# A change to a kernel

A Trainium2 kernel in Tile. Each change is traced through the code before it is run; then its result is given, and at the end why.

## The inputs

From the reference program:

~~~python
kernel_name = 'mk_conv_preact_d2_conv_nchw512_8a238e'
~~~

The reference program's inputs, by name, type and shape:

~~~text
x: float32 [8, 512, 32, 32]
L0_conv_cv1_w: float32 [512, 512, 1, 1]
L0_conv_cv1_bn: float32 [4, 512]
L0_conv_cv2_w: float32 [512, 1024, 1, 1]
L0_conv_cv2_bn: float32 [4, 512]
L0_conv_m_cv1_w: float32 [2, 256, 256, 3, 3]
L0_conv_m_cv1_bn: float32 [2, 4, 256]
L0_conv_m_qkv_w: float32 [2, 768, 256, 1, 1]
L0_conv_m_rw: float32 [2, 1, 4, 64, 1, 32]
L0_conv_m_rh: float32 [2, 1, 4, 64, 32, 1]
L0_conv_m_cv2_w: float32 [2, 256, 256, 1, 1]
L0_conv_m_cv2_bn: float32 [2, 4, 256]
L1_conv_conv: float32 [512, 512, 1, 1]
L1_conv_S: float32 [512, 16]
L1_conv_T: float32 [512, 16]
~~~

## The kernel

This version passes the check below. Parts that the changes do not touch are left out, as marked.

~~~python
from contextlib import ExitStack
import concourse.bass as bass
import concourse.tile as tile
from concourse import mybir
from concourse.bass import ts
from concourse.masks import make_identity
from concourse._compat import with_exitstack
F32 = mybir.dt.float32
F32R = mybir.dt.float32r
BF16 = mybir.dt.bfloat16
AF = mybir.ActivationFunctionType
ALU = mybir.AluOpType
AX = mybir.AxisListType
PSUM = bass.MemoryType.PSUM
DRAM = bass.MemoryType.DRAM
P = 128
NB = 8
CT = 4
IT = 2
F = 32
HW = F * F
HALF = 512
NBLK = 2
HD = 64
NG = 16
QB = 256
NJ = HW // P
WT = F // 4
PT = 6
POINTS = (1, 2, 3, 4, 0, 5)
# ... lines 31 to 38 stand in the diff
    const = ctx.enter_context(tc.tile_pool(name="const", bufs=1))
    pool = ctx.enter_context(tc.tile_pool(name="pool", bufs=1))
    small = ctx.enter_context(tc.tile_pool(name="small", bufs=2))
    dram = ctx.enter_context(tc.tile_pool(name="dram", bufs=1, space=DRAM))
    ps_a = ctx.enter_context(tc.tile_pool(name="ps_a", bufs=2, space=PSUM))
    ps_t = ctx.enter_context(tc.tile_pool(name="ps_t", bufs=2, space=PSUM))
    ps_o = ctx.enter_context(tc.tile_pool(name="ps_o", bufs=2, space=PSUM))
    def mid(name, shape=(P, HW), dt=F32):
        return pool.tile(list(shape), dt, tag="mid", bufs=N_MID, name=name)
    def ld(name, shape=(P, HW)):
        return pool.tile(list(shape), F32, tag="ld", bufs=N_LD, name=name)
    def half_parts(name):
        return pool.tile([P, 2, HALF], F32R, tag="cv", bufs=N_CV, name=name)
    def half_tile(name):
        return pool.tile([P, HALF], F32, tag="t", bufs=N_T, name=name)
    def acc_tile(name):
        return ps_a.tile([P, 2, HALF], F32, tag="acc", name=name)
    def bank(name):
        return ps_t.tile([P, HALF], F32, tag="bank", name=name)
    def whole(ps):
        return ps.rearrange("p h n -> p (h n)")
    def rows(ap):
# ... lines 61 to 71 stand in the diff
        h, l = mid(f"{name}_h", dt=F32R), mid(f"{name}_l", dt=F32R)
# ... lines 73 to 81 stand in the diff
            t = ld(f"x_{n}_{k}")
            nc.sync.dma_start(out=t, in_=x[n, ts(k, P), :])
            tiles.append(t)
        return tiles
    xs0 = load_x(0)
    bn_sb = const.tile([P, 4, BN_ALL], F32, name="bn_sb")
# ... lines 88 to 91 left out
    rw_sb = const.tile([P, NBLK, IT, F], F32, name="rw_sb")
    rh_sb = const.tile([P, NBLK, IT, F], F32, name="rh_sb")
    nc.scalar.dma_start(out=rw_sb, in_=rw)
    nc.scalar.dma_start(out=rh_sb, in_=rh)
    ident = const.tile([P, P], F32, name="ident")
    make_identity(nc, ident)
    mhalf = const.tile([P, BN_ALL], F32, name="mhalf")
    nc.gpsimd.memset(mhalf, -0.5)
    gmat = const.tile([P, P], F32, name="gmat")
    nc.gpsimd.memset(gmat, 1.0 / 16.0)
    g3 = gmat.rearrange("p (g e) -> p g e", e=16)
    nc.gpsimd.affine_select(out=g3, in_=g3, pattern=[[-16, 8], [0, 16]], compare_op=ALU.is_ge, fill=0.0, base=0, channel_multiplier=1)
    nc.gpsimd.affine_select(out=g3, in_=g3, pattern=[[16, 8], [0, 16]], compare_op=ALU.is_ge, fill=0.0, base=15, channel_multiplier=-1)
    bn_s = const.tile([P, BN_ALL], F32, name="bn_s")
    bn_b = const.tile([P, BN_ALL], F32, name="bn_b")
    nc.vector.tensor_scalar_add(bn_b, bn_sb[:, 3], 1e-3)
    nc.gpsimd.tensor_tensor(bn_s, bn_b, mhalf, ALU.pow)
    nc.vector.tensor_tensor(bn_s, bn_s, bn_sb[:, 0], ALU.mult)
    nc.vector.tensor_tensor(bn_b, bn_sb[:, 2], bn_s, ALU.mult)
# ... lines 111 to 179 stand in the diff
            ps = bank(f"gm_{self.name}")
            nc.tensor.matmul(ps[:, :CT], gmat, self.mv[:, :, 0], start=True, stop=True)
            gm = small.tile([P, CT], F32, tag="gm", name=f"gms_{self.name}")
            nc.vector.tensor_copy(gm, ps[:, :CT])
            d = small.tile([P, CT], F32, tag="gd", name=f"gd_{self.name}")
# ... lines 185 to 194 stand in the diff
            nc.vector.scalar_tensor_tensor(self.off, gm, -1.0, self.rstd, ALU.mult, ALU.mult)
        def apply(self, k, h):
            name = f"xn_{self.name}_{k}_{h}"
            t, p = half_tile(name), half_parts(f"{name}_p")
            nc.gpsimd.tensor_scalar(
                t, self.tiles[k][:, ts(h, HALF)], self.rstd[:, k : k + 1], self.off[:, k : k + 1], ALU.mult, ALU.add
# ... lines 201 to 221 stand in the diff
            y4 = yr.rearrange("p r (t k) -> p r t k", k=4)
            nc.vector.scalar_tensor_tensor(ab, y4[:, :, :, 0:2], -3.0, d[:, :, :, 1:3], ALU.mult, ALU.add)
            b, a = ab[:, :, :, 0], ab[:, :, :, 1]
            d0, e, cc, g = (d[:, :, :, k] for k in range(4))
            for half in range(2):
                v = mid(f"v_{name}_{c}_{half}", (P, 3, F, WT))
                if half == 0:
                    nc.vector.tensor_tensor(v[:, 0], a, b, ALU.add)
                    nc.vector.tensor_tensor(v[:, 1], a, b, ALU.subtract)
                    nc.vector.scalar_tensor_tensor(v[:, 2], e, 2.0, cc, ALU.mult, ALU.add)
                else:
                    nc.vector.scalar_tensor_tensor(v[:, 0], e, -2.0, cc, ALU.mult, ALU.add)
                    nc.vector.scalar_tensor_tensor(v[:, 1], d0, -4.0, cc, ALU.mult, ALU.add)
                    nc.vector.scalar_tensor_tensor(v[:, 2], e, -4.0, g, ALU.mult, ALU.add)
                f[c][half] = v.rearrange("p j r t -> p j (r t)")
        for half in range(2):
            for c in range(IT):
                h, l = (mid(f"v{s}_{name}_{c}_{half}", (P, 3, RP), F32R) for s in "hl")
                for t in (h, l):
                    edge = t.rearrange("p j (r t) -> p j r t", t=WT)[:, :, 0 : F + 2 : F + 1]
                    nc.gpsimd.memset(edge.bitcast(F32), 0.0)
                src, inner = f[c][half], slice(WT, WT + F * WT)
                rounded(h[:, :, inner], src, "p")
                rest(l[:, :, inner], src, h[:, :, inner], "v")
# ... lines 246 to 252 stand in the diff
            a4 = whole(acc).rearrange("p (j n) -> p j n", n=QB)
            l2 = last.rearrange("p (j n) -> p j n", n=QB)
            for j in range(PT):
# ... lines 256 to 269 stand in the diff
            nc.scalar.copy(cp, a4[:, 1:4:2])
# ... lines 271 to 282 stand in the diff
            zf = mid(f"z_{name}_{co}")
# ... lines 284 to 476 stand in the diff
        for j in range(2):
            nc.sync.dma_start(out=weffs[j], in_=conv[:, 2 * j : 2 * j + 2])
        scr = mid("scr", (P, 8, 2 * CT, NG))
        gi = scr[:, 0]
        gi_i = scr[:, 7].bitcast(mybir.dt.int32)
        nc.gpsimd.iota(gi_i, pattern=[[0, 2 * CT], [1, NG]], base=-NG, channel_multiplier=0)
# ... lines 483 to 485 left out
        cols = small.tile([P, 4, 2 * CT], F32, tag="cols", bufs=1, name="cols")
        top, rsum, gain, idx = (cols[:, j] for j in range(4))
        def wide(v):
            return v.unsqueeze(2).to_broadcast(full)
        e, oh, lower = scr[:, 1], scr[:, 2], scr[:, 3]
        nc.vector.tensor_reduce(top, sc, AX.X, ALU.max)
        nc.vector.tensor_tensor(e, sc, wide(top), ALU.subtract)
        nc.scalar.activation(e, e, AF.Exp)
        nc.vector.tensor_reduce(rsum, e, AX.X, ALU.add)
        nc.vector.reciprocal(rsum, rsum)
        nc.vector.tensor_tensor(e, e, wide(rsum), ALU.mult)
        nc.vector.tensor_reduce(gain, e, AX.X, ALU.max)
        nc.vector.tensor_tensor(oh, e, wide(gain), ALU.is_equal)
        nc.vector.tensor_tensor(oh, oh, gi, ALU.mult)
        nc.vector.tensor_reduce(idx, oh, AX.X, ALU.min)
        nc.vector.tensor_tensor(oh, gi, wide(idx), ALU.is_equal)
        nc.vector.tensor_tensor(lower, gi, wide(idx), ALU.is_gt)
        oht = mid("oht", (NG, 2, HALF))
        for a in range(2):
            ps = bank(f"oht_{a}")
# ... lines 506 to 519 left out
        for k in range(CT):
            ps = bank(f"rank_{k}")
            terms = [(ones, lower[:, CT + c]) for c in range(CT)] + [(ones, oh[:, CT + c]) for c in range(k)]
# ... lines 523 to 529 left out
        ps = bank("rkt")
# ... lines 531 to 536 left out
        nc.gpsimd.iota(io_i, pattern=[[1, HALF]], base=0, channel_multiplier=0)
        nc.vector.tensor_copy(io[:, 0], io_i)
        pi = small.tile([P, CT], F32, tag="pi", bufs=1, name="pi")
        pi_i = small.tile([P, CT], mybir.dt.int32, tag="pi_i", bufs=1, name="pi_i")
        nc.gpsimd.iota(pi_i, pattern=[[P, CT]], base=0, channel_multiplier=1)
        nc.vector.tensor_copy(pi, pi_i)
        pts = [mid(f"pt_{k}", (P, 2, HALF)) for k in range(2)]
        pt = [pts[k // 2][:, k % 2] for k in range(CT)]
        for k in range(CT):
            nc.vector.tensor_scalar(pt[k], row, pi[:, k : k + 1], None, ALU.is_equal)
        for m in range(CT):
            ps = bank(f"r2_{m}")
            for k in range(CT):
                nc.tensor.matmul(ps[:, :1], pt[k][:, ts(m, P)], rank[:, 0, k : k + 1], start=(k == 0), stop=(k == CT - 1))
            nc.vector.tensor_copy(rank[:, 1, m : m + 1], ps[:, :1])
        wp = [mid(f"wp_{k}", (P, 2, HALF), F32R) for k in range(CT)]
        for k in range(CT):
            split(wp[k], weff[k])
        perms = [mid(f"perm_{k}", (P, 2, HALF), F32R) for k in range(2)]
# ... lines 556 to 558 left out
        for i in range(CT):
            ps = bank(f"w2_{i}")
            for k in range(CT):
                for j in range(2):
                    nc.tensor.matmul(
                        ps, wp[k][:, j, ts(i, P)], perm[k], start=(k + j == 0), stop=(k == CT - 1 and j == 1)
# ... lines 565 to 622 stand in the diff
def kernel(**inputs):
    import numpy as np
    import concourse.bacc as bacc
    from concourse.bass_utils import run_bass_kernel_spmd
    a = {k: np.asarray(v) for k, v in inputs.items()}
    def tiled(w):
        w = w.reshape(*w.shape[:-2], -1, P, w.shape[-1])
        return np.swapaxes(w, -3, -2)
    def units(w):
        o, i = w.shape
# ... lines 633 to 637 left out
    def by_inputs(w):
        o, i = w.shape
        return list(w.T.reshape(i // 256, 2, P, o).transpose(0, 2, 1, 3))
    win = by_inputs(a["L0_conv_cv1_w"][:, :, 0, 0]) + by_inputs(a["L0_conv_cv2_w"][:, :, 0, 0])
    for i in range(NBLK):
        qkv = a["L0_conv_m_qkv_w"][i, :, :, 0, 0]
        uq = units(qkv[:512])
        win.append(np.stack([uq[0], uq[2], uq[1], uq[3]], 1))
        wv = qkv[512:].T.reshape(IT, P, 256).transpose(1, 0, 2).reshape(P, 512)
        um = units(a["L0_conv_m_cv2_w"][i, :, :, 0, 0]).transpose(1, 0, 2, 3).reshape(P, 512)
        win.append(np.concatenate([wv, um], 1))
    win = np.stack([w.reshape(P, 1024) for w in win])
    w3 = a["L0_conv_m_cv1_w"].reshape(NBLK, IT, P, IT, P, 3, 3)
    taps = w3.transpose(0, 1, 5, 4, 6, 3, 2).reshape(NBLK, IT, 3, P, 3, 256)
# ... lines 652 to 664 left out
    for name, v in arrays.items():
        v = np.ascontiguousarray(v)
        given[f"in_{name}"] = v
        args.append(nc.dram_tensor(f"in_{name}", v.shape, mybir.dt.from_np(v.dtype), kind="ExternalInput").ap())
    args.append(nc.dram_tensor("out_0", (NB, 512, HW), F32, kind="ExternalOutput").ap())
# ... lines 670 to 673 left out
~~~

## The check

Each version is built for the chip and then run in the instruction-level simulator with its race detector on. The run must end, and the outputs must be finite and agree with the reference within bounds. A version can fail by a data race, a semaphore race, a deadlock, NaN or inf, wrong values, a read of memory that it has not written, or a refusal by the build. The simulator fills memory that was never written with NaN and refuses most reads of bytes that still belong to an earlier tile. Tile gives a tile its slot at its first write; tiles of one tag take their slots in the order in which the code first writes them, while other ready work may be reordered; a deadlock over slots is found when the kernel is built.

## Change 1, to the kernel above

~~~diff
--- before.py
+++ after.py
@@ -31,8 +31,9 @@
 RP = (F + 2) * WT
 BN_CV1, BN_CV2, BN_M1, BN_M2, BN_ALL = 0, 4, 8, 12, 16
 W_CV1, W_CV2, W_BLK = 0, 2, 6
-N_M1 = 9
-N_MID, N_LD, N_W, N_Y, N_CV, N_T = 26, 4, 4, 4, 6, 3
+UNITS = 4
+N_M1 = PT * 3 * IT // UNITS
+N_MID, N_LD, N_W, N_Y, N_CV, N_T = 26, 4, 8, 4, 5, 3
 @with_exitstack
 def conv_preact_kernel(ctx: ExitStack, tc: tile.TileContext, x, win, taps, bn, rw, rh, conv, s_in, t_in, out):
     nc = tc.nc
@@ -61,11 +62,10 @@
         return ap.rearrange("p (r c) -> p r c", c=F)
     def rounded(dst, src, eng):
         if eng == "v":
-            nc.vector.tensor_copy(dst, src)
-        elif eng == "p":
-            nc.gpsimd.tensor_scalar(dst, src, 1.0, 1.0, ALU.mult, ALU.mult)
-        else:
-            nc.scalar.copy(dst, src)
+            return nc.vector.tensor_copy(dst, src)
+        if eng == "p":
+            return nc.gpsimd.tensor_scalar(dst, src, 1.0, 1.0, ALU.mult, ALU.mult)
+        return nc.scalar.copy(dst, src)
     def rest(dst, src, h, eng):
         (nc.vector if eng == "v" else nc.gpsimd).tensor_tensor(dst, src, h, ALU.subtract)
     def parts(name, src, hi="v", lo="v"):
@@ -73,9 +73,13 @@
         rounded(h, src, hi)
         rest(l, src, h, lo)
         return h, l
-    def split(p, src, hi="v", lo="v"):
-        rounded(p[:, 0], src, hi)
+    def split(p, src, hi="v", lo="v", pin=False):
+        ins = rounded(p[:, 0], src, hi)
+        if pin:
+            pinned(ins)
         rest(p[:, 1], src, p[:, 0], lo)
+    def pinned(ins):
+        tc.keep_in_program_order(ins)
     def load_x(n):
         tiles = []
         for k in range(CT):
@@ -111,69 +115,67 @@
     nc.vector.tensor_tensor(bn_b, bn_sb[:, 1], bn_b, ALU.subtract)
     def bn_silu(dst, src, col):
         nc.scalar.activation(dst, src, AF.Silu, bias=bn_b[:, col : col + 1], scale=bn_s[:, col : col + 1])
-    class Chunk:
-        def __init__(self, name):
+    store = nc.scalar.dma_start
+    class Weights:
+        def __init__(self, name, chunks):
             self.name, self.uses = name, 0
-            self.d = dram.tile([P, 2, 1024], F32, name=f"wd_{name}")
-        def put(self, src, at=0, hi="a", lo="v"):
-            n = src.shape[-1]
-            h, l = mid(f"ph_{self.name}_{at}", (P, n), F32R), mid(f"pl_{self.name}_{at}", (P, n), F32R)
-            rounded(h, src, hi)
-            rest(l, src, h, lo)
-            nc.sync.dma_start(out=self.d[:, 0, at : at + n], in_=h.bitcast(F32))
-            nc.sync.dma_start(out=self.d[:, 1, at : at + n], in_=l.bitcast(F32))
-        def get(self):
+            self.d = dram.tile([P, 2, chunks * UNITS * P], F32, name=f"wd_{name}")
+        def get(self, chunk):
             self.uses += 1
-            t = pool.tile([P, 2, 1024], F32R, tag="w", bufs=N_W, name=f"w_{self.name}_{self.uses}")
-            nc.sync.dma_start(out=t.bitcast(F32), in_=self.d)
+            t = pool.tile([P, 2, HALF], F32R, tag="w", bufs=N_W, name=f"w_{self.name}_{self.uses}")
+            nc.sync.dma_start(out=t.bitcast(F32), in_=self.d[:, :, ts(chunk, HALF)])
             return t
     def unit(chunk, u, m=P):
         return chunk[:, 0, u * P : u * P + m], chunk[:, 1, u * P : u * P + m]
-    chunks = {}
-    def plain_weights(first, count, lo="v"):
-        for i in range(first, first + count):
-            t = mid(f"win_{i}")
-            nc.sync.dma_start(out=t, in_=win[i])
-            chunks[i] = Chunk(f"c{i}")
-            chunks[i].put(t, lo=lo)
-    m1 = [[Chunk(f"m1_{i}_{j}") for j in range(N_M1)] for i in range(NBLK)]
+    def plain_weights(name, first, count, room):
+        res = Weights(name, 2 * count)
+        tiles = [room(f"win_{name}_{i}") for i in range(count)]
+        for i, t in enumerate(tiles):
+            nc.sync.dma_start(out=t, in_=win[first + i])
+        for i, t in enumerate(tiles):
+            for h in range(2):
+                p = half_parts(f"pw_{name}_{i}_{h}")
+                split(p, t[:, ts(h, HALF)], hi="a")
+                store(out=res.d[:, :, ts(2 * i + h, HALF)], in_=p.bitcast(F32))
+        return res
+    m1 = [[Weights(f"m1_{i}_{co}", N_M1) for co in range(IT)] for i in range(NBLK)]
     def conv3_weights(i):
         e, v = nc.gpsimd, nc.vector
-        for co in range(IT):
-            for dy in range(3):
-                name = f"{i}_{co}_{dy}"
-                w = mid(f"tap_{name}", (P, 3, 256))
-                nc.sync.dma_start(out=w, in_=taps[i, co, dy])
-                u = mid(f"u_{name}", (P, 4, 256))
-                s = mid(f"us_{name}", (P, 4, 256))
-                h, l, hl = (mid(f"m1{j}_{name}", (P, 4, 256), F32R) for j in range(3))
-                e.tensor_tensor(s[:, 0], w[:, 0], w[:, 2], ALU.add)
-                v.scalar_tensor_tensor(s[:, 1], w[:, 0], 0.25, w[:, 2], ALU.mult, ALU.add)
-                v.tensor_tensor(u[:, 0], s[:, 0], w[:, 1], ALU.add)
-                v.tensor_tensor(u[:, 1], s[:, 0], w[:, 1], ALU.subtract)
-                v.scalar_tensor_tensor(u[:, 2], w[:, 1], 0.5, s[:, 1], ALU.mult, ALU.add)
-                v.scalar_tensor_tensor(u[:, 3], w[:, 1], -0.5, s[:, 1], ALU.mult, ALU.add)
-                v.tensor_scalar(s[:, 0:2], u[:, 0:2], -1.0 / 6.0, None, ALU.mult)
-                v.tensor_scalar(s[:, 2:4], u[:, 2:4], 1.0 / 6.0, None, ALU.mult)
-                e.tensor_scalar(u[:, 0], w[:, 0], 0.25, 1.0, ALU.mult, ALU.mult)
-                nc.scalar.copy(h, s)
-                nc.scalar.copy(hl[:, 0], u[:, 0])
-                nc.scalar.copy(hl[:, 1], w[:, 2])
-                v.tensor_tensor(l, s, h, ALU.subtract)
-                e.tensor_tensor(hl[:, 2], u[:, 0], hl[:, 0], ALU.subtract)
-                e.tensor_tensor(hl[:, 3], w[:, 2], hl[:, 1], ALU.subtract)
-                for p in range(PT):
-                    c, at = divmod(((co * PT + p) * 3 + dy) * 256, 1024)
-                    for j, t in enumerate((h, l)):
-                        src = t[:, p] if p < 4 else hl[:, p - 4 + 2 * j]
-                        nc.sync.dma_start(out=m1[i][c].d[:, j, at : at + 256], in_=src.bitcast(F32))
+        pieces = [(co, dy) for co in range(IT) for dy in range(3)]
+        ws = [mid(f"tap_{i}_{co}_{dy}", (P, 3, 256)) for co, dy in pieces]
+        for (co, dy), w in zip(pieces, ws):
+            nc.sync.dma_start(out=w, in_=taps[i, co, dy])
+        for (co, dy), w in zip(pieces, ws):
+            name = f"{i}_{co}_{dy}"
+            u = mid(f"u_{name}", (P, 4, 256))
+            s = mid(f"us_{name}", (P, 4, 256))
+            h, l, hl = (mid(f"m1{j}_{name}", (P, 4, 256), F32R) for j in range(3))
+            e.tensor_tensor(s[:, 0], w[:, 0], w[:, 2], ALU.add)
+            v.scalar_tensor_tensor(s[:, 1], w[:, 0], 0.25, w[:, 2], ALU.mult, ALU.add)
+            v.tensor_tensor(u[:, 0], s[:, 0], w[:, 1], ALU.add)
+            v.tensor_tensor(u[:, 1], s[:, 0], w[:, 1], ALU.subtract)
+            v.scalar_tensor_tensor(u[:, 2], w[:, 1], 0.5, s[:, 1], ALU.mult, ALU.add)
+            v.scalar_tensor_tensor(u[:, 3], w[:, 1], -0.5, s[:, 1], ALU.mult, ALU.add)
+            v.tensor_scalar(s[:, 0:2], u[:, 0:2], -1.0 / 6.0, None, ALU.mult)
+            v.tensor_scalar(s[:, 2:4], u[:, 2:4], 1.0 / 6.0, None, ALU.mult)
+            e.tensor_scalar(u[:, 0], w[:, 0], 0.25, 1.0, ALU.mult, ALU.mult)
+            nc.scalar.copy(h, s)
+            nc.scalar.copy(hl[:, 0], u[:, 0])
+            nc.scalar.copy(hl[:, 1], w[:, 2])
+            v.tensor_tensor(l, s, h, ALU.subtract)
+            e.tensor_tensor(hl[:, 2], u[:, 0], hl[:, 0], ALU.subtract)
+            e.tensor_tensor(hl[:, 3], w[:, 2], hl[:, 1], ALU.subtract)
+            dst = m1[i][co].d.rearrange("q s (p y m) -> q s p y m", p=PT, y=3)
+            for j, t in enumerate((h, l)):
+                store(out=dst[:, j, 0:4, dy], in_=t.bitcast(F32))
+                store(out=dst[:, j, 4:6, dy], in_=hl[:, 2 * j : 2 * j + 2].bitcast(F32))
     class GroupNorm:
         def __init__(self, name, tiles):
             self.name, self.tiles = name, tiles
             self.mv = small.tile([P, CT, 2], F32, tag="mv", name=f"mv_{name}")
             self.st = small.tile([P, CT, 2, 6], F32, tag="st", name=f"st_{name}")
         def stats(self, k, h):
-            nc.vector.bn_stats(self.st[:, k, h], self.tiles[k][:, ts(h, HALF)])
+            pinned(nc.vector.bn_stats(self.st[:, k, h], self.tiles[k][:, ts(h, HALF)]))
             if h == 1:
                 nc.vector.bn_aggr(self.mv[:, k], self.st[:, k].rearrange("p h s -> p (h s)"))
         def finish(self):
@@ -185,10 +187,9 @@
             nc.vector.tensor_tensor(d, self.mv[:, :, 0], gm, ALU.subtract)
             nc.vector.tensor_tensor(d, d, d, ALU.mult)
             nc.vector.tensor_tensor(d, d, self.mv[:, :, 1], ALU.add)
-            ps = bank(f"gv_{self.name}")
-            nc.tensor.matmul(ps[:, :CT], gmat, d, start=True, stop=True)
+            nc.tensor.matmul(ps[:, CT : 2 * CT], gmat, d, start=True, stop=True)
             v = small.tile([P, CT], F32, tag="gv", name=f"gvs_{self.name}")
-            nc.vector.tensor_scalar_add(v, ps[:, :CT], 1e-5)
+            nc.vector.tensor_scalar_add(v, ps[:, CT : 2 * CT], 1e-5)
             self.rstd = small.tile([P, CT], F32, tag="gr", name=f"gr_{self.name}")
             nc.gpsimd.tensor_tensor(self.rstd, v, mhalf[:, :CT], ALU.pow)
             self.off = small.tile([P, CT], F32, tag="go", name=f"go_{self.name}")
@@ -201,21 +202,22 @@
             )
             split(p, t, hi="a")
             return p
-    def accumulate(ps, terms, halves=(0, 1)):
+    def accumulate(ps, terms, h):
         for n, ((wh, wl), (xh, xl)) in enumerate(terms):
             for j, (w, v) in enumerate(((wh, xh), (wh, xl), (wl, xh))):
-                for h in halves:
-                    nc.tensor.matmul(
-                        ps[:, h], w, v[:, ts(h, HALF)], start=(n + j == 0), stop=(n == len(terms) - 1 and j == 2)
-                    )
-    def transformed(name, y):
+                nc.tensor.matmul(
+                    ps, w, v[:, ts(h, HALF)], start=(n + j == 0), stop=(n == len(terms) - 1 and j == 2)
+                )
+    def transformed(name, y, pin=False):
         res = [[None, None] for _ in range(IT)]
         f = [[None, None] for _ in range(IT)]
         for c in range(IT):
             yr = rows(y[c])
             d = mid(f"d_{name}_{c}", (P, F, WT, 4))
             df = d.rearrange("p r t k -> p r (t k)")
-            nc.vector.tensor_tensor(df[:, :, 1:31], yr[:, :, 2:32], yr[:, :, 0:30], ALU.subtract)
+            ins = nc.vector.tensor_tensor(df[:, :, 1:31], yr[:, :, 2:32], yr[:, :, 0:30], ALU.subtract)
+            if pin and c == 0:
+                pinned(ins)
             nc.gpsimd.tensor_scalar(df[:, :, 0:1], yr[:, :, 1:2], 1.0, 1.0, ALU.mult, ALU.mult)
             nc.gpsimd.tensor_scalar(df[:, :, 31:32], yr[:, :, 30:31], -1.0, 1.0, ALU.mult, ALU.mult)
             ab = mid(f"ab_{name}_{c}", (P, F, WT, 2))
@@ -246,7 +248,7 @@
                 res[c][half] = (h, l)
         return res
     def conv3(name, i, v):
-        ws, z = {}, []
+        w, z = None, []
         for co in range(IT):
             acc = acc_tile(f"m1_{name}_{co}")
             last = bank(f"m1b_{name}_{co}")
@@ -256,14 +258,14 @@
                 dst = a4[:, j] if j < 4 else l2[:, j - 4]
                 for dy in range(3):
                     for c in range(IT):
-                        u = ((co * PT + j) * 3 + dy) * IT + c
-                        if u // 8 not in ws:
-                            ws[u // 8] = m1[i][u // 8].get()
-                        wh, wl = unit(ws[u // 8], u % 8)
+                        u = (j * 3 + dy) * IT + c
+                        if u % UNITS == 0:
+                            w = m1[i][co].get(u // UNITS)
+                        wh, wl = unit(w, u % UNITS)
                         vh, vl = v[c][j // 3]
-                        for n, (w, m) in enumerate(((wh, vh), (wh, vl), (wl, vh))):
+                        for n, (a, m) in enumerate(((wh, vh), (wh, vl), (wl, vh))):
                             nc.tensor.matmul(
-                                dst, w, m[:, j % 3, dy * WT : dy * WT + QB],
+                                dst, a, m[:, j % 3, dy * WT : dy * WT + QB],
                                 start=(dy + c + n == 0), stop=(dy == 2 and c == IT - 1 and n == 2),
                             )
             cp = mid(f"cp_{name}_{co}", (P, 2, QB))
@@ -271,12 +273,12 @@
             st = mid(f"st_{name}_{co}", (P, 2, 2, QB))
             nc.vector.tensor_tensor(st[:, 0], a4[:, 0:4:2], cp, ALU.add)
             nc.vector.tensor_tensor(st[:, 1], a4[:, 0:4:2], cp, ALU.subtract)
-            s, u, t, w = st[:, 0, 0], st[:, 0, 1], st[:, 1, 0], st[:, 1, 1]
+            s, u, t, r = st[:, 0, 0], st[:, 0, 1], st[:, 1, 0], st[:, 1, 1]
             zp = mid(f"zp_{name}_{co}", (P, QB, 4))
             tm = mid(f"tm_{name}_{co}", (P, 2, QB))
             nc.vector.tensor_tensor(tm[:, 0], l2[:, 0], s, ALU.add)
-            nc.vector.scalar_tensor_tensor(tm[:, 1], w, 8.0, t, ALU.mult, ALU.add)
-            nc.vector.scalar_tensor_tensor(zp[:, :, 1], w, 2.0, t, ALU.mult, ALU.add)
+            nc.vector.scalar_tensor_tensor(tm[:, 1], r, 8.0, t, ALU.mult, ALU.add)
+            nc.vector.scalar_tensor_tensor(zp[:, :, 1], r, 2.0, t, ALU.mult, ALU.add)
             nc.vector.scalar_tensor_tensor(zp[:, :, 2], u, 4.0, s, ALU.mult, ALU.add)
             nc.vector.tensor_tensor(zp[:, :, 0], tm[:, 0], u, ALU.add)
             nc.vector.tensor_tensor(zp[:, :, 3], l2[:, 1], tm[:, 1], ALU.add)
@@ -284,193 +286,237 @@
             bn_silu(zf, zp.rearrange("p n k -> p (n k)"), BN_M1 + IT * i + co)
             z.append(parts(f"z_{name}_{co}", zf))
         return z
-    def projections(name, i, z):
-        wq = chunks[W_BLK + 2 * i].get()
-        wv = chunks[W_BLK + 2 * i + 1].get()
-        lo, hi = slice(0, HD), slice(HD, P)
-        qk = []
-        for hp in range(IT):
-            kf = mid(f"kf_{name}_{hp}")
-            nc.gpsimd.tensor_tensor(
-                rows(kf),
-                rw_sb[:, i, hp].unsqueeze(1).to_broadcast([P, F, F]),
-                rh_sb[:, i, hp].unsqueeze(2).to_broadcast([P, F, F]),
-                ALU.add,
-            )
-            ps = acc_tile(f"q_{name}_{hp}")
-            accumulate(ps, [(unit(wq, 4 * hp + c), z[c]) for c in range(IT)])
-            q = [mid(f"q_{name}_{hp}_{h}", dt=F32R) for h in range(2)]
-            pf = whole(ps)
-            nc.scalar.mul(q[0][lo], pf[lo], HD**-0.5)
-            nc.scalar.mul(q[1][hi], pf[hi], HD**-0.5)
-            nc.vector.scalar_tensor_tensor(q[0][hi], pf[lo], HD**-0.5, q[0][lo], ALU.mult, ALU.subtract)
-            nc.vector.scalar_tensor_tensor(q[1][lo], pf[hi], HD**-0.5, q[1][hi], ALU.mult, ALU.subtract)
-            ps = acc_tile(f"k_{name}_{hp}")
-            accumulate(ps, [(unit(wq, 4 * hp + 2 + c), z[c]) for c in range(IT)])
-            nc.vector.tensor_tensor(kf, whole(ps), kf, ALU.add)
-            kh = mid(f"kh_{name}_{hp}", dt=F32R)
-            rounded(kh, kf, "v")
-            kx = [mid(f"kx_{name}_{hp}_{h}", dt=F32R) for h in range(2)]
-            rest(kx[0][lo], kf[lo], kh[lo], "v")
-            rest(kx[1][hi], kf[hi], kh[hi], "v")
-            nc.vector.tensor_copy(kx[0][hi], kh[lo])
-            nc.scalar.copy(kx[1][lo], kh[hi])
-            qk.append((q, kh, kx))
-        vt = []
-        for j4 in range(2):
-            ps = acc_tile(f"v_{name}_{j4}")
-            for j in range(4):
-                dst = ps[:, j // 2, ts(j % 2, 256)]
+    lo, hi = slice(0, HD), slice(HD, P)
+    def keys_sum(name, i, z, hp, w):
+        kf = mid(f"kf_{name}_{hp}")
+        nc.gpsimd.tensor_tensor(
+            rows(kf),
+            rw_sb[:, i, hp].unsqueeze(1).to_broadcast([P, F, F]),
+            rh_sb[:, i, hp].unsqueeze(2).to_broadcast([P, F, F]),
+            ALU.add,
+        )
+        ps = acc_tile(f"k_{name}_{hp}")
+        for h in range(2):
+            accumulate(ps[:, h], [(unit(w, 2 + c), z[c]) for c in range(IT)], h)
+        nc.vector.tensor_tensor(kf, whole(ps), kf, ALU.add)
+        return kf
+    def keys_parts(name, kf, low):
+        kh = mid(f"kh_{name}", dt=F32R)
+        rounded(kh, kf, "v")
+        kx = [mid(f"kx_{name}_{h}", dt=F32R) for h in range(2)]
+        rest(kx[0][lo], kf[lo], kh[lo], low)
+        rest(kx[1][hi], kf[hi], kh[hi], "p")
+        return kh, kx
+    def keys_moved(kh, kx):
+        nc.vector.tensor_copy(kx[0][hi], kh[lo])
+        nc.scalar.copy(kx[1][lo], kh[hi])
+    def queries(name, z, hp, w):
+        ps = acc_tile(f"q_{name}_{hp}")
+        for h in range(2):
+            accumulate(ps[:, h], [(unit(w, c), z[c]) for c in range(IT)], h)
+        return whole(ps)
+    def queries_parts(name, ps, h):
+        q = mid(f"q_{name}_{h}", dt=F32R)
+        a, b = ((lo, hi), (hi, lo))[h]
+        nc.scalar.mul(q[a], ps[a], HD**-0.5)
+        nc.vector.scalar_tensor_tensor(q[b], ps[a], HD**-0.5, q[a], ALU.mult, ALU.subtract)
+        return q
+    def values(name, z, w, j4):
+        vt = mid(f"vt_{name}_{j4}", (P, 4, 256))
+        for j2 in range(2):
+            if j4 == 0:
+                ps = bank(f"v_{name}_{j4}_{j2}")
+            else:
+                ps = ps_o.tile([P, HALF], F32, tag="po", name=f"v_{name}_{j4}_{j2}")
+            for j in range(2):
                 n = 0
                 for c in range(IT):
-                    wh, wl = unit(wv, 2 * c, 256)
-                    zh, zl = (t[:, ts(4 * j4 + j, P)] for t in z[c])
+                    wh, wl = unit(w, 2 * c, 256)
+                    zh, zl = (t[:, ts(4 * j4 + 2 * j2 + j, P)] for t in z[c])
                     for a, b in ((zh, wh), (zh, wl), (zl, wh)):
-                        nc.tensor.matmul(dst, a, b, start=(n == 0), stop=(n == 5))
+                        nc.tensor.matmul(ps[:, ts(j, 256)], a, b, start=(n == 0), stop=(n == 5))
                         n += 1
-            t = mid(f"vt_{name}_{j4}", (P, 4, 256))
-            (nc.vector.tensor_copy if j4 == 0 else nc.scalar.copy)(t.rearrange("p j c -> p (j c)"), whole(ps))
-            vt.append(t)
-        return qk, vt, wv
-    def logits(name, qk, it):
-        q, kh, kx = qk
-        es = []
-        den = small.tile([P, 2], F32, tag="den", bufs=4, name=f"den_{name}")
-        for h in range(2):
+            nc.scalar.copy(vt[:, 2 * j2 : 2 * j2 + 2].rearrange("p j c -> p (j c)"), ps)
+        return vt
+    def projected(name, i, z, also):
+        w = qkw[i].get(0)
+        kf = keys_sum(name, i, z, 0, w)
+        kh, kx = keys_parts(f"{name}_0", kf, "v")
+        keys_moved(kh, kx)
+        ps = queries(name, z, 0, w)
+        qks = [[[queries_parts(f"{name}_0", ps, h) for h in range(2)], kh, kx]]
+        wv = vmw[i].get(0)
+        vt = [values(name, z, wv, 0)]
+        also[1] = lambda: vt.append(values(name, z, wv, 1))
+        later = []
+        def step2():
+            later.append(qkw[i].get(1))
+            later.append(keys_sum(name, i, z, 1, later[0]))
+        def step3():
+            qks.append([[], *keys_parts(f"{name}_1", later[1], "p")])
+        def step4():
+            keys_moved(*qks[1][1:])
+        def step5():
+            later.append(queries(name, z, 1, later[0]))
+            qks[1][0].append(queries_parts(f"{name}_1", later[2], 0))
+            qks[1][0].append(queries_parts(f"{name}_1", later[2], 1))
+        also.update({2: step2, 3: step3, 4: step4, 5: step5})
+        return qks, vt
+    def attention(name, qks, vt, also):
+        todo, res = [], []
+        def logits(t, h):
+            hp, it = divmod(t, NJ)
+            q, kh, kx = qks[hp]
             r = slice(HD * h, HD * h + HD)
-            ps = acc_tile(f"lg_{name}_{h}")
+            ps = acc_tile(f"lg_{name}_{t}_{h}")
             for jh in range(2):
                 nc.tensor.matmul(ps[:, jh], q[h][:, ts(it, P)], kx[h][:, ts(jh, HALF)], start=True, stop=False)
             for jh in range(2):
                 nc.tensor.matmul(ps[:, jh], q[h][r, ts(it, P)], kh[r, ts(jh, HALF)], start=False, stop=True)
-            nmax = small.tile([P, 1], F32, tag="nmax", bufs=4, name=f"nm_{name}_{h}")
+            nmax = small.tile([P, 1], F32, tag="nmax", bufs=4, name=f"nm_{name}_{t}_{h}")
             nc.vector.tensor_reduce(nmax, whole(ps), AX.X, ALU.max, negate=True)
-            e = mid(f"e_{name}_{h}")
-            nc.scalar.activation(e, whole(ps), AF.Exp, bias=nmax, accum_out=den[:, h : h + 1])
-            es.append(e)
-        rden = small.tile([P, 2], F32, tag="rden", bufs=4, name=f"rden_{name}")
-        nc.vector.reciprocal(rden, den)
-        rd = small.tile([P, 2, HD], F32, tag="rd", bufs=3, name=f"rd_{name}")
-        nc.gpsimd.tensor_scalar(rd, rden.unsqueeze(2).to_broadcast([P, 2, HD]), 1.0, 1.0, ALU.mult, ALU.mult)
-        return es, rd
-    def attention(name, qks, vt):
-        state, res = {}, []
-        def finish(hp, it, es, rd):
-            iq, i2 = divmod(it, QB // P)
-            u = f"{name}_{hp}_{iq}"
-            if it == 0:
+            e = mid(f"e_{name}_{t}_{h}")
+            nc.scalar.activation(e, whole(ps), AF.Exp, bias=nmax, accum_out=state["den"][:, h : h + 1])
+            return e
+        def transposes(t, h, g, e, et):
+            pt = bank(f"pt_{name}_{t}_{h}_{g}").rearrange("p (j i) -> p j i", i=P)
+            for j in range(4):
+                nc.tensor.transpose(pt[:, j], e[:, ts(4 * g + j, P)], ident)
+            dst = et[h][g][:, :, ts(t % 2, P)]
+            if g == 0:
+                nc.scalar.copy(dst, pt)
+            else:
+                nc.vector.tensor_copy(dst, pt)
+        def sums(t, j, et, po):
+            for h in range(2):
+                c0 = P * (t // NJ) + HD * h
+                nc.tensor.matmul(
+                    po[HD * h : HD * h + HD, 0], vt[j // 4][:, j % 4, c0 : c0 + HD], et[h][j // 4][:, j % 4],
+                    start=(j == 0), stop=(j == NJ - 1),
+                )
+            if j < NJ - 1:
+                return
+            hp, it = divmod(t, NJ)
+            if it == 1:
                 res.append([mid(f"o{s}_{name}_{hp}", dt=F32R) for s in "hl"])
-            if i2 == 0:
-                state["et"] = [[mid(f"et_{u}_{h}_{g}", (P, 4, QB)) for g in range(2)] for h in range(2)]
-                state["po"] = ps_o.tile([P, 2, QB], F32, tag="po", name=f"po_{u}")
-            et, po = state["et"], state["po"]
+            rb = small.tile([P, QB], F32, tag="rb", name=f"rb_{name}_{t}")
+            nc.scalar.copy(rb, po[:, 1])
+            o = small.tile([P, QB], F32, tag="o", name=f"o_{name}_{t}")
+            nc.vector.tensor_tensor(o, po[:, 0], rb, ALU.mult)
+            oh, ol = (r[:, ts(it // 2, QB)] for r in res[hp])
+            soon = "v" if t == IT * NJ - 1 else "p"
+            rounded(oh, o, soon)
+            rest(ol, o, oh, soon)
+        def some_sums(count):
+            for _ in range(min(count, len(todo))):
+                sums(*todo.pop(0))
+        state, before, et, po = {}, None, None, None
+        for t in range(IT * NJ + 1):
+            es = []
+            if t < IT * NJ and t in also:
+                also[t]()
+            if t < IT * NJ:
+                state["den"] = small.tile([P, 2], F32, tag="den", bufs=4, name=f"den_{name}_{t}")
+            if before and t % 2:
+                et = [[mid(f"et_{name}_{t}_{h}_{g}", (P, 4, QB)) for g in range(2)] for h in range(2)]
+                po = ps_o.tile([P, 2, QB], F32, tag="po", name=f"po_{name}_{t}")
             for h in range(2):
+                if t < IT * NJ:
+                    es.append(logits(t, h))
                 for g in range(2):
-                    pt = bank(f"pt_{u}_{i2}_{h}_{g}").rearrange("p (j i) -> p j i", i=P)
-                    for j in range(4):
-                        nc.tensor.transpose(pt[:, j], es[h][:, ts(4 * g + j, P)], ident)
-                    dst = et[h][g][:, :, ts(i2, P)]
-                    if g == 0:
-                        nc.vector.tensor_copy(dst, pt)
-                    else:
-                        nc.scalar.copy(dst, pt)
-            nc.tensor.transpose(po[:, 1, ts(i2, P)], rd.rearrange("p h d -> p (h d)"), ident)
-            if i2 < QB // P - 1:
-                return
-            for j in range(NJ):
-                for h in range(2):
-                    c0 = P * hp + HD * h
-                    nc.tensor.matmul(
-                        po[HD * h : HD * h + HD, 0], vt[j // 4][:, j % 4, c0 : c0 + HD], et[h][j // 4][:, j % 4],
-                        start=(j == 0), stop=(j == NJ - 1),
-                    )
-            rb = small.tile([P, QB], F32, tag="rb", name=f"rb_{u}")
-            nc.scalar.copy(rb, po[:, 1])
-            o = small.tile([P, QB], F32, tag="o", name=f"o_{u}")
-            nc.vector.tensor_tensor(o, po[:, 0], rb, ALU.mult)
-            oh, ol = (t[:, ts(iq, QB)] for t in res[hp])
-            rounded(oh, o, "p")
-            rest(ol, o, oh, "p")
-        before = None
-        for hp in range(IT):
-            for it in range(NJ):
-                got = logits(f"{name}_{hp}_{it}", qks[hp], it)
-                if before:
-                    finish(*before)
-                before = (hp, it, *got)
-        finish(*before)
+                    if before:
+                        transposes(t - 1, h, g, before[0][h], et)
+                    some_sums(1)
+            if before:
+                nc.tensor.transpose(po[:, 1, ts((t - 1) % 2, P)], before[1].rearrange("p h d -> p (h d)"), ident)
+                if t % 2 == 0:
+                    todo += [(t - 1, j, et, po) for j in range(NJ)]
+            if t < IT * NJ:
+                rden = small.tile([P, 2], F32, tag="rden", bufs=4, name=f"rden_{name}_{t}")
+                nc.vector.reciprocal(rden, state["den"])
+                rd = small.tile([P, 2, HD], F32, tag="rd", bufs=3, name=f"rd_{name}_{t}")
+                nc.gpsimd.tensor_scalar(
+                    rd, rden.unsqueeze(2).to_broadcast([P, 2, HD]), 1.0, 1.0, ALU.mult, ALU.mult
+                )
+                before = (es, rd)
+        if IT * NJ in also:
+            also[IT * NJ]()
+        some_sums(NJ)
         return res
-    def block_end(n, wv, o, y):
-        ps = [acc_tile(f"m2_{n}_0_{co}") for co in range(IT)]
+    def block_end(name, i, o, put):
+        w = vmw[i].get(1)
+        ps = {}
         for h in range(2):
             for co in range(IT):
-                accumulate(ps[co], [(unit(wv, 4 + IT * co + c), o[c]) for c in range(IT)], halves=(h,))
-        res = y_tiles(f"y2_{n}")
-        for co in range(IT):
-            t = mid(f"m2s_{n}_0_{co}")
-            bn_silu(t, whole(ps[co]), BN_M2 + co)
-            nc.vector.tensor_tensor(res[co], y[co], t, ALU.add)
-        return res
-    def outer(name, ws, moving, count, h):
+                if h == 1:
+                    t = ps_o.tile([P, HALF], F32, tag="po", name=f"m2_{name}_{co}_{h}")
+                else:
+                    t = bank(f"m2_{name}_{co}_{h}")
+                accumulate(t, [(unit(w, IT * co + c), o[c]) for c in range(IT)], h)
+                ps[co, h] = t
+        for h in range(2):
+            for co in range(IT):
+                t = mid(f"m2s_{name}_{co}_{h}", (P, HALF))
+                bn_silu(t, ps[co, h], BN_M2 + IT * i + co)
+                put(t, co, h)
+    def outer(name, w, moving, order, h):
         ps = [acc_tile(f"{name}_{h}_{j}") for j in range(2)]
-        w = None
-        for k in range(count):
-            if k % 2 == 0:
-                w = ws[k // 2].get()
+        for n, k in enumerate(order):
+            wk = w.get(k)
             p = moving(k, h)
             for co in range(CT):
-                wh, wl = unit(w, 4 * (k % 2) + co)
+                wh, wl = unit(wk, co)
                 for j, (a, b) in enumerate(((wh, p[:, 0]), (wh, p[:, 1]), (wl, p[:, 0]))):
-                    nc.tensor.matmul(
-                        ps[co // 2][:, co % 2], a, b, start=(k + j == 0), stop=(k == count - 1 and j == 2)
+                    ins = nc.tensor.matmul(
+                        ps[co // 2][:, co % 2], a, b, start=(n + j == 0), stop=(n == len(order) - 1 and j == 2)
                     )
+                    if n + co + j == 0:
+                        pinned(ins)
         return [ps[co // 2][:, co % 2] for co in range(CT)]
     spilled = {}
-    def spill(p, n, k, h):
-        d = dram.tile([P, 2, HALF], F32, tag=f"sp{k}{h}", bufs=2, name=f"sp_{n}_{k}_{h}")
-        nc.sync.dma_start(out=d, in_=p.bitcast(F32))
+    def spill(t, n, k, h):
+        d = dram.tile([P, HALF], F32, tag=f"sp{k}{h}", bufs=2, name=f"sp_{n}_{k}_{h}")
+        store(out=d, in_=t)
         spilled[n, k, h] = d
     def conv1(n, gn, y1, h):
-        ps = outer(f"cv1_{n}", [chunks[W_CV1 + j] for j in range(2)], gn.apply, CT, h)
+        ps = outer(f"cv1_{n}", cv1w, gn.apply, range(CT), h)
         for co in (2, 3, 0, 1):
             t = y1[co - 2][:, ts(h, HALF)] if co >= 2 else half_tile(f"y0_{n}_{co}_{h}")
             bn_silu(t, ps[co], BN_CV1 + co)
-            p = half_parts(f"y_{n}_{co}_{h}")
-            split(p, t, hi="p")
-            spill(p, n, co, h)
+            spill(t, n, co, h)
     def y_tiles(name):
         return [pool.tile([P, HW], F32, tag="y", bufs=N_Y, name=f"{name}_{c}") for c in range(IT)]
-    def conv2(n, wv, o, y2, tiles, gn):
-        ws = [chunks[W_CV2 + j] for j in (3, 2, 0, 1)]
+    def conv2(n, o, y2, tiles, gn, between):
         def moving(k, h):
-            name = f"c2_{n}_{k}_{h}"
-            p = half_parts(name)
-            if k < 2:
-                split(p, y3[k, h], hi="a")
-            elif k < 4:
-                split(p, y2[k - 2][:, ts(h, HALF)], hi="p")
+            p = half_parts(f"c2_{n}_{k}_{h}")
+            if k < 4:
+                src = pool.tile([P, HALF], F32, tag="r", bufs=2, name=f"ry_{n}_{k}_{h}")
+                nc.sync.dma_start(out=src, in_=spilled.pop((n, k, h)))
+            elif k < 6:
+                src = y2[k - 4][:, ts(h, HALF)]
             else:
-                nc.sync.dma_start(out=p.bitcast(F32), in_=spilled.pop((n, k - 4, h)))
+                src = y3[k - 6, h]
+            if h == 0:
+                split(p, src, hi="p" if k in (4, 5) else "a", pin=k not in (4, 5))
+            else:
+                split(p, src, hi="a", lo="p")
             return p
         y3 = {}
-        ps = [acc_tile(f"m2_{n}_1_{co}") for co in range(IT)]
+        def put(t, co, h):
+            nc.vector.tensor_tensor(t, t, y2[co][:, ts(h, HALF)], ALU.add)
+            y3[co, h] = t
+        block_end(f"{n}_1", 1, o, put)
         for h in range(2):
-            for co in range(IT):
-                accumulate(ps[co], [(unit(wv, 4 + IT * co + c), o[c]) for c in range(IT)], halves=(h,))
-        for h in range(2):
-            for co in range(IT):
-                t = y3[co, h] = half_tile(f"y3_{n}_{co}_{h}")
-                bn_silu(t, ps[co][:, h], BN_M2 + IT + co)
-                nc.vector.tensor_tensor(t, t, y2[co][:, ts(h, HALF)], ALU.add)
-        for h in range(2):
-            ps = outer(f"cv2_{n}", ws, moving, 2 * CT, h)
+            ps = outer(f"cv2_{n}", cv2w, moving, (4, 5, 0, 1, 2, 3, 6, 7), h)
+            if h == 0:
+                between()
             for co in range(CT):
-                t = half_tile(f"cv2s_{n}_{co}_{h}")
+                t = mid(f"cv2s_{n}_{co}_{h}", (P, HALF))
                 bn_silu(t, ps[co], BN_CV2 + co)
                 x = tiles[co][:, ts(h, HALF)]
                 nc.vector.tensor_tensor(x, x, t, ALU.add)
                 gn.stats(co, h)
-    w_l1 = [Chunk(f"l1_{j}") for j in range(2)]
+    l1w = Weights("l1", CT)
     def last_weights():
         weffs = [mid(f"weff_{k}", (P, 2, HALF)) for k in range(2)]
         weff = [weffs[k // 2][:, k % 2] for k in range(CT)]
@@ -565,58 +611,73 @@
                     )
             wl = mid(f"wl_{i}", (P, HALF))
             nc.vector.tensor_scalar(wl, ps, gain[:, i : i + 1], None, ALU.mult)
-            w_l1[i // 2].put(wl, (i % 2) * HALF)
+            p = half_parts(f"wlp_{i}")
+            split(p, wl)
+            store(out=l1w.d[:, :, ts(i, HALF)], in_=p.bitcast(F32))
     def last_conv(n, tiles, gn):
         for h in range(2):
-            ps = outer(f"l1_{n}", w_l1, gn.apply, CT, h)
+            ps = outer(f"l1_{n}", l1w, gn.apply, range(CT), h)
             for co in range(CT):
                 x = tiles[co][:, ts(h, HALF)]
                 nc.vector.tensor_tensor(x, ps[co], x, ALU.add)
-                nc.sync.dma_start(out=out[n, ts(co, P), ts(h, HALF)], in_=x)
-    def norm_of(n, xs):
-        gn = GroupNorm(f"a{n}", xs)
-        for k in range(CT):
+                store(out=out[n, ts(co, P), ts(h, HALF)], in_=x)
+    def stats_of(gn, ks):
+        for k in ks:
             for h in range(2):
                 gn.stats(k, h)
-        gn.finish()
-        return gn
-    plain_weights(W_CV1, 2)
-    gn = norm_of(0, xs0)
+    cv1w = plain_weights("cv1", W_CV1, 2, mid)
+    gn = GroupNorm("a0", xs0)
+    stats_of(gn, range(CT))
+    gn.finish()
     y1 = y_tiles("y1_0")
     for h in range(2):
         conv1(0, gn, y1, h)
     conv3_weights(0)
-    plain_weights(W_BLK, 2)
+    qkw, vmw = [], []
+    qkw.append(plain_weights("qk0", W_BLK, 1, mid))
+    vmw.append(plain_weights("vm0", W_BLK + 1, 1, mid))
     v = transformed("0_0", y1)
-    conv3_weights(1)
-    plain_weights(W_BLK + 2, 2)
-    plain_weights(W_CV2, 4)
     pending = None
     for n in range(NB):
+        more = n < NB - 1
         z = conv3(f"{n}_0", 0, v)
+        if n == 0:
+            conv3_weights(1)
+            qkw.append(plain_weights("qk1", W_BLK + 2, 1, mid))
+            vmw.append(plain_weights("vm1", W_BLK + 3, 1, mid))
         if pending:
             last_conv(*pending)
-        qk, vt, wv = projections(f"{n}_0", 0, z)
-        if n < NB - 1:
-            gn = norm_of(n + 1, load_x(n + 1))
-        o = attention(f"{n}_0", qk, vt)
-        y2 = block_end(n, wv, o, y1)
+        also = {}
+        qk, vt = projected(f"{n}_0", 0, z, also)
+        if more:
+            gn = GroupNorm(f"a{n + 1}", load_x(n + 1))
+            for k in range(CT):
+                also[8 + k] = lambda k=k: stats_of(gn, (k,))
+            also[IT * NJ] = gn.finish
+        o = attention(f"{n}_0", qk, vt, also)
+        y2 = y_tiles(f"y2_{n}")
+        def put(t, co, h):
+            nc.vector.tensor_tensor(y2[co][:, ts(h, HALF)], y1[co][:, ts(h, HALF)], t, ALU.add)
+        block_end(f"{n}_0", 0, o, put)
         v = transformed(f"{n}_1", y2)
-        if n < NB - 1:
+        if more:
             y1 = y_tiles(f"y1_{n + 1}")
             conv1(n + 1, gn, y1, 0)
         z = conv3(f"{n}_1", 1, v)
-        if n < NB - 1:
+        if more:
             conv1(n + 1, gn, y1, 1)
-        qk, vt, wv = projections(f"{n}_1", 1, z)
-        o = attention(f"{n}_1", qk, vt)
+        if n == 0:
+            cv2w = plain_weights("cv2", W_CV2, 4, ld)
+        also = {}
+        qk, vt = projected(f"{n}_1", 1, z, also)
+        o = attention(f"{n}_1", qk, vt, also)
+        xs = load_x(n)
+        gn2 = GroupNorm(f"b{n}", xs)
+        ahead = []
+        conv2(n, o, y2, xs, gn2, lambda: ahead.append(transformed(f"{n + 1}_0", y1, pin=True) if more else None))
+        v = ahead[0]
         if n == 0:
             last_weights()
-        xs = load_x(n)
-        gn2 = GroupNorm(f"b{n}", xs)
-        conv2(n, wv, o, y2, xs, gn2)
-        if n < NB - 1:
-            v = transformed(f"{n + 1}_0", y1)
         gn2.finish()
         pending = (n, xs, gn2)
     last_conv(*pending)
~~~

### Trace

1. Hunks in the diff's order.
- Constants: `UNITS = 4`, `N_M1 = 9`, `N_W` 4 to 8, `N_CV` 6 to 5.
- `rounded` returns its instruction. `split` gets `pin`, and `pinned` calls `tc.keep_in_program_order`.
- `Chunk` becomes `Weights` (DRAM, 512-column pieces). `plain_weights` and `conv3_weights` are rewritten, with stores on the scalar queue.
- `GroupNorm.finish` uses one bank for both matmuls. `accumulate` takes one half.
- `conv3` indexes weights per `co`. `projections` is cut into pieces run from `also`, and `attention` spreads its `sums`.
- `block_end` uses `bank` and `po`. `outer` takes an order, `spill` stores fp32, `conv2` uses a new tag `r`, and `between` runs `transformed` early.
- `last_weights` moves after `conv2`. Main order changes, and cv2 weights go through `ld`.

2. SBUF space. `w` was 4 x 8 KiB and is 8 x [P,2,512] fp32 = 8 x 4 KiB, both 32 KiB. `cv` loses one 4 KiB slot. `r` adds 2 x 2 KiB. The net change is zero bytes. New `mid` shapes are at most 4 KiB, which `d` (1024 fp32) already needs.

3. PSUM space. `acc` takes 2 x 2 banks, `bank` 2 and `po` 2, making 8. The new `[P, HALF]` tiles under `po` are 2 KiB, as `[P, 2, QB]` is.

4. Are weight addresses right? `N_M1 = 6*3*2//4 = 9`, and 9 x 512 = 4608 = 6*3*256, so `"q s (p y m)"` fits. `dst[:, j, 0:4, dy]` puts p at (p*3+dy)*256. The reader's `u = (j * 3 + dy) * IT + c` times 128 is the same address. At j=5, dy=2, c=1, u=35 lies in chunk 8, unit 3, the last. `hl[:, 2 * j : 2 * j + 2]` gives 0,1 (high) and 2,3 (low), as the old `p - 4 + 2 * j` did. At `co=1` u=0 fetches again, and the inner variable is now `a`, so `w` is not overwritten.

5. The others. The qk window has 8 units: `get(hp)` with `unit(w, c)` and `unit(w, 2 + c)` equals old `4*hp+c` and `4*hp+2+c`. In vm, chunk 0 is the values and chunk 1 equals old units 4 and up. For cv2, old chunk 3 went with y3, 2 with y2, and 0 and 1 with the spills. Now k 0-3 spill, 4-5 y2, 6-7 y3, with `w.get(k)`: the same pairing. l1 writes `ts(i, HALF)` and reads `get(k)`. Flags in `outer` use the position n, so k=4 at n=0 starts and k=7 at n=7 stops.

6. Are DRAM bytes written before each read? `qkw[1]` and `vmw[1]` are appended at n=0 after the first `conv3`; their first use is block 1. `cv2w` is set before `conv2(0)`. l1 is written by `last_weights` at n=0 and first read by `last_conv` at n=1. `sp{k}{h}` has bufs=2: sp_1 is written before sp_0 is read, and sp_2 comes after `conv2(0)` has popped sp_0. This closes.

7. `finish` in one bank: the second matmul to columns 4:8 has start=True and clears bits over the bank. The Trainium skill's PSUM page says only bits are cleared, not data, and no group is still accumulating; columns 0:4 were copied to `gm` already, and `d` depends on that copy. The same holds for `values`: group j=0 ends before j=1 starts in the bank.

8. `attention` by hand. At t=0 only logits run. At t=1, `also[1]` fills `vt[1]` through two `po` tiles, which are copied out, then et_1 and po_1 are made and logits 0 transposed to slot 0. t=2 fills slot 1 and queues 8 sums for t=1. At t=3 et_3 and po_3 appear, and 4 sums run; 4 more at t=4 empty `todo` before the next 8 are added. po_5 at t=5 finds po_1 read. t=16 transposes 15 and queues its sums; `some_sums(NJ)` runs all 8. `res` is appended at t=1 and t=9 (it=1), and quarters 0 to 3 are filled by it=1,3,5,7.

9. Can a transpose into `po[:, 1]` clear bits amid the sums? Both transposes of a `po` stand in the code at t=1 and t=2, before its sums at t=3. The two h groups write partitions 0-63 and 64-127, different quadrants, which the skill's PSUM page calls independent.

10. Does the `also` work arrive on time? hp=1 logits start at t=8. kh and kx come at t=3, the moved halves at t=4, and q at t=5, appended to `qks[1][0]`. `gn.finish` at key 16 is skipped by `t < IT * NJ` in the loop and called after it; the stats run at t=8..11. `conv1(n + 1)` follows. This closes.

11. Do 26 `mid` slots suffice? Around t=4: z 4, hp0 5, hp1 kh and kx 3, vt 2, et 8 = 22, es 2 live plus one new = 25. `res` (2) is first written after the last sums of et_1, so 14+4+2+2 = 22. At step5: z dies with the queries' matmuls before the q writes. At t=6: 5+5+2+2+8 = 22, plus es 3 = 25. From t=8 hp0's 5 are dead. With o of hp1 it is 5+2+4+8+3 = 22. No point exceeds 26.

12. `mid` elsewhere. `conv3_weights(1)` has z 4, taps 6 and 5 per piece. `between` has y3 2, f 4, the result 8. `last_weights` now runs with v's 8 live instead of o's 4. Printed tiles at its fullest: weffs 2, pts 2, wp 4, perms 2, plus a few = about 12, so near 20. Some of its lines are left out; the verdict does not rest on them.

13. Other tags.
- `ld`: x_1 is last read in `conv1(1, ..., 1)`, before the four cv2 windows, which are split before `load_x(0)`. `last_conv` reads precede the next `load_x`.
- `y`: y1_1 takes y1_0's slots after `put` read them, and y2_n lives through `conv2`.
- `cv` 5 and `r` 2: each k holds one, released by its own matmuls or split.
- `acc`: `outer` holds both in `conv2` h=0 over `between()`, but `transformed` takes no PSUM.
- `block_end`: two `bank` then two `po`, all free after attention's last sums.
- `gr`/`go`: b_n lives till `last_conv`, a_{n+1} till `conv1` h=1, two at most.

14. Operand legality. `rest(..., "p")` on `kx`, `kf`, `kh` is all SBUF; no GpSimd operand is PSUM. Vector's `rest` has both inputs starting in one quadrant. `queries_parts` has one PSUM tensor and one SBUF tensor, as the PSUM page demands. Softmax `den` is set per t before the activation.

15. `tc.keep_in_program_order`: its body is not printed. By name it holds program order on an instruction; the liveness counts above follow program order, so holding it adds no cycle that they show.

16. Forecast: no fault was found. The riskiest access is the early use of `mid` in attention with z still live; it closes because `later.append(queries(name, z, 1, later[0]))` ends z before the q tiles, giving a peak of 25 of 26. What remains is the pin call and the unseen part of `last_weights`.

Verdict before the run: it passes the check (chance of passing: 82 in 100).

### Result

The version passed the check.

## Why change 1 passed

A near version deadlocked:

~~~text
DeadlockException: Deadlock detected!
Tile x_2_0_5202 (needed by I-5203, InstDMACopy from kernel.py::84) is waiting for a slot of tag 'ld' of pool 'pool' (bufs=4); all of that tag's slots are held by x_0_0_3977, x_0_1_3979, x_0_2_3981, x_0_3_3983.
Tile m2s_0_1_1_1_4026 (needed by I-4027, InstActivation from kernel.py::114) is waiting for a slot of tag 't' of pool 'pool' (bufs=3); all of that tag's slots are held by m2s_0_1_0_0_4017, m2s_0_1_0_1_4023, m2s_0_1_1_0_4020.
[cut]
~~~

From that version to this one (the hunks that bear on the fault; 15 others are left out):

~~~diff
--- before.py
+++ after.py
@@ -427,5 +457,5 @@
         for h in range(2):
             for co in range(IT):
-                t = half_tile(f"m2s_{name}_{co}_{h}")
+                t = mid(f"m2s_{name}_{co}_{h}", (P, HALF))
                 bn_silu(t, ps[co, h], BN_M2 + IT * i + co)
                 put(t, co, h)
@@ -461,11 +491,14 @@
             p = half_parts(f"c2_{n}_{k}_{h}")
             if k < 4:
-                t = half_tile(f"ry_{n}_{k}_{h}")
-                nc.sync.dma_start(out=t, in_=spilled.pop((n, k, h)))
-                split(p, t, hi="a")
+                src = pool.tile([P, HALF], F32, tag="r", bufs=2, name=f"ry_{n}_{k}_{h}")
+                nc.sync.dma_start(out=src, in_=spilled.pop((n, k, h)))
             elif k < 6:
-                split(p, y2[k - 4][:, ts(h, HALF)], hi="p")
+                src = y2[k - 4][:, ts(h, HALF)]
             else:
-                split(p, y3[k - 6, h], hi="a")
+                src = y3[k - 6, h]
+            if h == 0:
+                split(p, src, hi="p" if k in (4, 5) else "a", pin=k not in (4, 5))
+            else:
+                split(p, src, hi="a", lo="p")
             return p
         y3 = {}
@@ -475,5 +508,7 @@
         block_end(f"{n}_1", 1, o, put)
         for h in range(2):
-            ps = outer(f"cv2_{n}", cv2w, moving, range(2 * CT), h)
+            ps = outer(f"cv2_{n}", cv2w, moving, (4, 5, 0, 1, 2, 3, 6, 7), h)
+            if h == 0:
+                between()
             for co in range(CT):
                 t = mid(f"cv2s_{n}_{co}_{h}", (P, HALF))
~~~

The place closest to breaking is slot order in `conv2`. `put` keeps four block-1 outputs as `y3[co, h] = t`, each live until `moving` splits it at k = 6 or 7.

In the near version these four came from `half_tile`, tag `t`, with three slots. The message shows `m2s_0_1_0_0`, `m2s_0_1_1_0` and `m2s_0_1_0_1` holding all three, and `m2s_0_1_1_1` waiting. Its `moving` also took `ry_...` from `t`, and `outer` ran `range(2 * CT)`. The `ry` tiles were therefore first written after the waiting `m2s`. The `cv` parts of k = 0 to 3 needed those `ry` tiles, and the `cv` parts that free `y3` come later in their tag. That closes a cycle, by the stated rule that tiles of one tag are first written in code order. The `x_2_0` wait on `ld` is likely a consequence, since `x_0` stays held by the stuck block.

Here `t = mid(f"m2s_{name}_{co}_{h}", (P, HALF))` and `src = pool.tile([P, HALF], F32, tag="r", bufs=2, ...)` keep both off `t`. Even k = 0 to 3 no longer wait on `y3`. The kernel before the change also had four `y3` in three `t` slots, but split `y3` first (`if k < 2`), which freed a slot.

On a chip. No chip run of this version is shown, and a pass in the simulator leaves that open.

The trace in hindsight. The forecast was right. Steps 11 to 13 carry the slot argument. Step 12 counts `y3` in `mid` and step 13 gives each `ry` an `r` slot and each k one `cv` tile, which is the real protection. However, step 13 never follows tag `t` and does not ask what four live `y3` tiles would do there; step 16 names `mid` pressure instead. The recount of step 11 agrees: 4 + 5 + 3 + 2 + 8 = 22, and 25 with three `e` tiles. Step 15 guesses at `tc.keep_in_program_order` from its name, and step 12 only estimates the tiles of `last_weights`, some of whose lines are left out; the pass settles both for this build. The trace named no fault.

To carry over. When a change keeps tiles alive across a later loop, count the live ones against their tag's slots, and check whether the reads that free them sit behind later tiles of that same tag or of another tag first written in code order.
